# FiLM linear attention, then parallel softmax attention and selective-scan mixing

A Trainium2 kernel in raw Bass, and a series of changes to it. Each change is traced through the code, then its result is given.

The kernel runs raw engine programs: `setup` turns the condition into per-batch scale, shift and gate values, `attend` computes the linear-attention layer and the softmax attention, and `mix` computes the convolution, selective scan, gating and final projection. In `attend` and `mix` every engine has its own `Fori` loop over the 8 batches, and intermediate results pass between the two through DRAM tensors such as `xm_d` and `attn_d`. Matmuls and transposes write fixed PSUM banks, mostly in pairs indexed by `c % 2` or `t % 2`, which the vector and scalar engines read out. Order between engines comes from semaphores; in `attend` and `mix` most of them count up across batches, so a wait there asks for `b` times the per-batch total plus an index. Some dependent vector instructions use `Link`, which makes the engine wait for its own previous instruction.

## The inputs

The reference program's inputs, by name, type and shape:

~~~text
x: float32 [8, 512, 512]
cond_2048: float32 [8, 1024]
mask_BxS_ik0: int32 [8, 512]
L0_cond_norm_scale: float32 [512]
L0_cond_norm_bias: float32 [512]
L0_cond_Wq: float32 [512, 512]
L0_cond_bq: float32 [512]
L0_cond_Wk: float32 [512, 512]
L0_cond_bk: float32 [512]
L0_cond_Wv: float32 [512, 512]
L0_cond_bv: float32 [512]
L0_cond_film_emb_W: float32 [1024, 1024]
L0_cond_film_emb_b: float32 [1024]
L0_cond_film_norm_scale: float32 [512]
L0_cond_film_norm_bias: float32 [512]
L0_cond_film_out_W: float32 [512, 512]
L0_cond_film_out_b: float32 [512]
L1_cond_ln1_g: float32 [512]
L1_cond_ln1_b: float32 [512]
L1_cond_Wqkv: float32 [512, 1536]
L1_cond_bqkv: float32 [1536]
L1_cond_Wproj: float32 [512, 512]
L1_cond_bproj: float32 [512]
L1_cond_W_ada: float32 [1024, 1536]
L1_cond_b_ada: float32 [1536]
L1_cond_W_in: float32 [512, 2048]
L1_cond_W_conv: float32 [1024, 1, 4]
L1_cond_b_conv: float32 [1024]
L1_cond_W_x: float32 [1024, 96]
L1_cond_W_dt: float32 [64, 1024]
L1_cond_b_dt: float32 [1024]
L1_cond_A_log: float32 [1024, 16]
L1_cond_D_param: float32 [1024]
L1_cond_W_out: float32 [1024, 512]
L1_cond_ln2_g: float32 [1024]
L1_cond_ln2_b: float32 [1024]
L1_cond_W_full: float32 [1024, 512]
L1_cond_b_full: float32 [512]
~~~

## The kernel

This version passes the check below. Parts that the changes do not touch are left out, as marked.

~~~python
from contextlib import ExitStack
import numpy as np
import concourse.bass as bass
from concourse import mybir
ALU = mybir.AluOpType
ACT = mybir.ActivationFunctionType
F32 = mybir.dt.float32
I32 = mybir.dt.int32
AX = mybir.AxisListType.X
P = 128
B, T, D, E = 8, 512, 512, 1024
TT, DC, EC = T // P, D // P, E // P
H0, DH0 = 16, 32
H1, DH1 = 8, 64
DI, N, RANK, TAPS = 1024, 16, 64, 4
IC = DI // P
QUAD = 4
XD = RANK + 2 * N
EPS = 1e-5
MASKED = -float(2 ** 100)
VECTORS = [
    ("L0_cond_norm_scale", 0, DC), ("L0_cond_norm_bias", 0, DC), ("L0_cond_bk", 0, DC),
    ("L0_cond_film_norm_scale", 0, DC), ("L0_cond_film_norm_bias", 0, DC),
    ("L1_cond_ln1_g", 0, DC), ("L1_cond_ln1_b", 0, DC), ("L1_cond_bqkv", 0, 2 * DC),
    ("L1_cond_b_conv", 0, IC), ("L1_cond_b_dt", 0, IC), ("L1_cond_D_param", 0, IC),
    ("L1_cond_ln2_g", 0, 2 * DC), ("L1_cond_ln2_b", 0, 2 * DC),
]
COL, NCOL = {}, 0
# ... lines 29 to 32 left out
NCUR = VALID + TT
class Link:
    def __init__(self, eng, sem, per):
        self.eng, self.sem, self.per = eng, sem, per
    def begin(self, b):
        self.base, self.n = b * self.per, 0
    def __call__(self, ins):
        ins.then_inc(self.sem, 1)
        self.n += 1
        self.eng.wait_ge(self.sem, self.base + self.n)
    def end(self):
        assert self.n == self.per, (self.n, self.per)
def build(nc, a, out):
    ctx = ExitStack()
    with ctx:
        def sem(name, c=ctx):
            return c.enter_context(nc.semaphore(name))
        def sb(name, shape, dt=F32, c=ctx):
            return c.enter_context(nc.sbuf_tensor(name, shape, dt))
        x1_d = nc.dram_tensor("x1_d", (B, T, D), F32, kind="Internal").ap()
        xm_d = nc.dram_tensor("xm_d", (B, P, DC, T), F32, kind="Internal").ap()
        attn_d = nc.dram_tensor("attn_d", (B, T, D), F32, kind="Internal").ap()
        gate_d = nc.dram_tensor("gate_d", (B, D), F32, kind="Internal").ap()
        b_d = nc.dram_tensor("b_d", (B, N, T), F32, kind="Internal").ap()
        bank = [ctx.enter_context(nc.psum_tensor(f"bank{i}", [P, 512], F32)) for i in range(8)]
# ... lines 58 to 63 left out
        def col(name, c):
            return cols[:, COL[name] + c:COL[name] + c + 1]
# ... lines 66 to 68 left out
def setup(nc, a, bank, ident, cols, bq8, aneg, convw, per_batch, gate_d):
    ctx = ExitStack()
    with ctx:
        def sem(name):
            return ctx.enter_context(nc.semaphore(name))
        def sb(name, shape, dt=F32):
            return ctx.enter_context(nc.sbuf_tensor(name, shape, dt))
# ... lines 76 to 98 left out
            def _(sp):
                sp.dma_start(cond[:], a["cond_2048"]).then_inc(cond_in, 16)
                for name, first, n in VECTORS:
                    src = a[name][first:first + n * P].rearrange("(c p) -> c p", p=P)
                    sp.dma_start(vecrows[COL[name]:COL[name] + n, :], src).then_inc(vec_in, 16)
                sp.dma_start(maskrows[:], a["mask_BxS_ik0"].rearrange("b (t p) -> (b t) p", p=P)).then_inc(mask_in, 16)
                sp.dma_start(wfilm[:], a["L0_cond_film_emb_W"].rearrange("(c p) n -> p c n", p=P)).then_inc(film_in, 16)
                sp.dma_start(film_bias[:], a["L0_cond_film_emb_b"].rearrange("(o n) -> o n", o=1).to_broadcast([B, 2 * D])).then_inc(film_in, 16)
                sp.wait_ge(rows_done, 5)
                sp.dma_start(gate_d, ada[:, 2 * D:3 * D]).then_inc(gate_out, 16)
                sp.wait_ge(gate_out, 16)
            @block.gpsimd
            def _(pool):
                nc.gpsimd.memset(zeros[:], 0.0).then_inc(zeroed, 1)
                pool.wait_ge(zeroed, 1)
                nc.gpsimd.affine_select(out=ident[:], in_=zeros[:], compare_op=ALU.not_equal, fill=1.0, base=0,
                                        pattern=[[-1, P]], channel_multiplier=1).then_inc(ident_done, 1)
            @block.scalar
            def _(act):
                act.dma_start(aneg[:], a["L1_cond_A_log"].rearrange("(c p) n -> p c n", p=P)).then_inc(par_in, 16)
                act.dma_start(convw[:], a["L1_cond_W_conv"].rearrange("(c p) o k -> p c (o k)", p=P)).then_inc(par_in, 16)
                act.dma_start(wada[:], a["L1_cond_W_ada"].rearrange("(c p) n -> p c n", p=P)).then_inc(ada_in, 16)
                act.dma_start(ada_bias[:], a["L1_cond_b_ada"].rearrange("(o n) -> o n", o=1).to_broadcast([B, 3 * D])).then_inc(ada_in, 16)
                act.wait_ge(cond_in, 16)
                nc.scalar.activation(scond[:], cond[:], ACT.Silu).then_inc(silu_done, 1)
                act.wait_ge(par_in, 32)
                nc.scalar.activation(aneg[:], aneg[:], ACT.Exp).then_inc(a_exp, 1)
            @block.tensor
            def _(pe):
                pe.wait_ge(ident_done, 1)
                pe.wait_ge(vec_in, 16 * len(VECTORS))
                nc.tensor.transpose(bank[0][:, 0:NCOL], vecrows[0:NCOL, :], ident[0:NCOL, 0:NCOL]).then_inc(turned, 1)
                pe.wait_ge(valid_done, 1)
                nc.tensor.transpose(bank[1][:, 0:B * TT], validrows[:], ident[0:B * TT, 0:B * TT]).then_inc(turned, 1)
                pe.wait_ge(silu_done, 1)
                for c in range(EC):
                    last = nc.tensor.transpose(bank[2][:, c * B:(c + 1) * B], scond[:, c * P:(c + 1) * P], ident[0:B, 0:B])
                last.then_inc(turned, 1)
                pe.wait_ge(condT_done, 1)
                for w, arrived, first, n in ((wfilm, film_in, 3, 2), (wada, ada_in, 5, 3)):
                    pe.wait_ge(arrived, 32)
                    for j in range(n):
                        for c in range(EC):
                            last = nc.tensor.matmul(bank[first + j][0:B, :], condT[:, c, :], w[:, c, j * D:(j + 1) * D],
                                                    start=(c == 0), stop=(c == EC - 1))
                        last.then_inc(cond_mm, 1)
                pe.wait_ge(rows_done, 5)
                for i in range(4 * DC):
                    src = film if i < 2 * DC else ada
                    j = i % (2 * DC)
                    last = nc.tensor.transpose(bank[0][:, i * B:(i + 1) * B], src[:, j * P:(j + 1) * P], ident[0:B, 0:B])
                last.then_inc(rows_turned, 1)
            @block.vector
            def _(dve):
                link = Link(dve, own, 100)
                link.begin(0)
                dve.wait_ge(mask_in, 16)
                nc.vector.tensor_scalar(validrows[:], maskrows[:], 1.0, None, ALU.not_equal).then_inc(valid_done, 1)
                dve.wait_ge(turned, 1)
                link(nc.vector.tensor_copy(cols[:], bank[0][:, 0:NCOL]))
                i = COL["L1_cond_bqkv"]
                nc.vector.tensor_scalar(bq8[:], cols[:, i:i + DC], DH1 ** -0.5, None, ALU.mult)
                dve.wait_ge(turned, 2)
                nc.vector.tensor_copy(per_batch[:, :, VALID:VALID + TT], bank[1][:, 0:B * TT].rearrange("p (b t) -> p b t", t=TT))
                dve.wait_ge(turned, 3)
                nc.vector.tensor_copy(condT[:], bank[2][:, 0:EC * B].rearrange("p (c b) -> p c b", b=B)).then_inc(condT_done, 1)
                dve.wait_ge(a_exp, 1)
                nc.vector.tensor_scalar(aneg[:], aneg[:], -1.0, None, ALU.mult)
                for j in range(5):
                    rows, bias, k = (film, film_bias, j) if j < 2 else (ada, ada_bias, j - 2)
                    dve.wait_ge(film_in if j < 2 else ada_in, 32)
                    dve.wait_ge(cond_mm, j + 1)
                    nc.vector.tensor_tensor(rows[:, k * D:(k + 1) * D], bank[3 + j][0:B, :], bias[:, k * D:(k + 1) * D],
                                            ALU.add).then_inc(rows_done, 1)
                dve.wait_ge(rows_turned, 1)
                t = bank[0][:, 0:4 * DC * B].rearrange("p (k c b) -> p k c b", k=4, b=B)
                for i, (g, bb, sc, sh, at_a, at_b) in enumerate((
                        ("L0_cond_film_norm_scale", "L0_cond_film_norm_bias", 0, 1, FILM_A, FILM_B),
                        ("L1_cond_ln1_g", "L1_cond_ln1_b", 3, 2, LN1_A, LN1_B))):
                    link(nc.vector.tensor_scalar(scale1[:, i], t[:, sc], 1.0, None, ALU.add))
                    for at, v in ((at_a, g), (at_b, bb)):
                        for c in range(DC):
                            last = nc.vector.tensor_scalar(per_batch[:, :, at + c], scale1[:, i, c, :],
                                                           cols[:, COL[v] + c:COL[v] + c + 1], None, ALU.mult)
                    link(last)
                    dst = per_batch[:, :, at_b:at_b + DC].rearrange("p b c -> p c b")
                    link(nc.vector.tensor_tensor(dst, dst, t[:, sh], ALU.add))
def attend(nc, a, bank, ident, cols, col, bq8, per_batch, x1_d, xm_d, attn_d):
    ctx = ExitStack()
    with ctx:
        def sem(name):
            return ctx.enter_context(nc.semaphore(name))
        def sb(name, shape, dt=F32):
            return ctx.enter_context(nc.sbuf_tensor(name, shape, dt))
        W = {}
# ... lines 194 to 198 left out
        X = sb("X", [P, TT, D])
        H = sb("H", [P, TT, D])
        NT = sb("NT", [P, DC, T])
        KT = sb("KT", [P, DC, T])
        Q = sb("Q", [P, TT, D])
        QT = sb("QT", [P, DC, T])
        V = sb("V", [P, TT, D])
        ATT = sb("ATT", [P, DC, P])
# ... lines 207 to 213 left out
        XM = sb("XM", [P, DC, T])
        Q2, K2 = sb("Q2", [P, DC, T]), sb("K2", [P, DC, T])
        V2 = sb("V2", [P, TT, D])
        PR = sb("PR", [P, 2, TT, T])
        PT = sb("PT", [P, TT, T])
        nsmax, rsum = sb("nsmax", [P, 2, TT]), sb("rsum", [P, H1, TT])
        rrec = sb("rrec", [P, H1, TT])
        stats = sb("stats", [P, TT, 6])
        mv, rs, rt = sb("mv", [P, TT, 2]), sb("rs", [P, TT]), sb("rt", [P, TT])
        veps, spare = sb("veps", [P, TT]), sb("spare", [P, 1])
        w_in = sem("w_in"); bias_in = sem("bias_in")
        x_in, mask_in = sem("x_in"), sem("mk_in")
        blocks_zero, blocks_done = sem("blocks_zero"), sem("blocks_done")
# ... lines 227 to 243 left out
        O_V, O_PV, O_P = 0, 4, 12
        t1_bank, m1_bank, t2_bank, sc_bank, pt_bank, o_bank = bank[0], bank[1:3], bank[3], bank[4:6], bank[6], bank[7]
        with nc.Block() as block:
            @block.sync
            def _(sp):
                for name in ("Wk", "Wq", "Wv", "film_out_W"):
                    sp.dma_start(W[name][:], a["L0_cond_" + name].rearrange("(c p) n -> p c n", p=P)).then_inc(w_in, 16)
                sp.dma_start(wqkv[:], a["L1_cond_Wqkv"].rearrange("(c p) n -> p c n", p=P)).then_inc(w_in, 16)
                sp.dma_start(wproj[:], a["L1_cond_Wproj"].rearrange("(c p) n -> p c n", p=P)).then_inc(w_in, 16)
                with sp.Fori(0, B) as b:
                    stored, normed = sp.to_reg(b * 16), sp.to_reg(b * TT)
                    sp.wait_ge(x1_out, stored)
                    sp.wait_ge(x1hat, normed)
                    sp.dma_start(X[:], a["x"][b].rearrange("(t p) d -> p t d", p=P)).then_inc(x_in, 16)
                    sp.wait_ge(mbias_done, b)
                    sp.dma_start(mask[:], a["mask_BxS_ik0"][bass.ds(b, 1), :].to_broadcast([P, T])).then_inc(mask_in, 16)
                    sp.wait_ge(m1_done, b * M1 + M1)
                    sp.dma_start(x1_d[b].rearrange("(t p) d -> p t d", p=P), X[:]).then_inc(x1_out, 16)
                    sp.wait_ge(t2_done, b * T2 + T2_X + DC)
                    sp.dma_start(xm_d[b], XM[:]).then_inc(xm_out, 16)
                    sp.wait_ge(o_done, b * O + O)
                    sp.dma_start(attn_d[b].rearrange("(t p) d -> p t d", p=P), H2[:]).then_inc(attn_out, 16)
                sp.wait_ge(x1_out, B * 16)
                sp.wait_ge(xm_out, B * 16)
                sp.wait_ge(attn_out, B * 16)
            @block.gpsimd
            def _(pool):
                nc.gpsimd.memset(blocks[:], 0.0).then_inc(blocks_zero, 1)
                pool.wait_ge(blocks_zero, 1)
                for g in range(P // DH0):
                    s = slice(g * DH0, (g + 1) * DH0)
                    nc.gpsimd.memset(blocks[s, :, s], 1.0).then_inc(blocks_done, 1)
                pool.wait_ge(blocks_done, P // DH0)
                pool.wait_ge(bias_in, 5 * 16)
                with pool.Fori(0, B) as b:
                    pool.wait_ge(t2_done, b * T2)
                    nc.gpsimd.tensor_copy(cur[:], per_batch[:, b, :]).then_inc(cur_done, 1)
                    for t in range(TT):
                        pool.wait_ge(xhat, b * TT + t + 1)
                        nc.gpsimd.tensor_tensor(X[:, t, :], X[:, t, :], bias["film"][:], ALU.add).then_inc(xb_done, 1)
            @block.scalar
            def _(act):
                for k, (name, first) in {"q": ("L0_cond_bq", 0), "v": ("L0_cond_bv", 0), "film": ("L0_cond_film_out_b", 0),
                                         "v1": ("L1_cond_bqkv", 2 * D), "proj": ("L1_cond_bproj", 0)}.items():
                    src = a[name][first:first + D].rearrange("(o n) -> o n", o=1).to_broadcast([P, D])
                    act.dma_start(bias[k][:], src).then_inc(bias_in, 16)
                def inv_std(b, i):
                    act.wait_ge(ln_var, b * 3 + i + 1)
                    nc.scalar.activation(rt[:], veps[:], ACT.Ln).then_inc(ln_ln, 1)
                    act.wait_ge(ln_ln, b * 3 + i + 1)
                    nc.scalar.activation(rs[:], rt[:], ACT.Exp, scale=-0.5).then_inc(ln_r0, 1)
                with act.Fori(0, B) as b:
                    inv_std(b, 0)
                    for c in range(DC):
                        act.wait_ge(t1_full, b * T1 + T1_X + c + 1)
                        nc.scalar.activation(NT[:, c, :], t1_bank[:], ACT.Identity, scale=col("L0_cond_norm_scale", c),
                                             bias=col("L0_cond_norm_bias", c)).then_inc(t1_done, 1)
                    for c in range(DC):
                        act.wait_ge(kmax, b * DC + c + 1)
                        nc.scalar.activation(KT[:, c, :], KT[:, c, :], ACT.Exp, bias=nkmax[:, c:c + 1],
                                             accum_out=kden[:, c:c + 1]).then_inc(kexp, 1)
                    for c in range(DC):
                        act.wait_ge(t1_full, b * T1 + T1_Q + c + 1)
                        nc.scalar.activation(QT[:, c, :], t1_bank[:], ACT.Exp).then_inc(t1_done, 1)
                    act.wait_ge(cur_done, b + 1)
                    for s in range(TT):
# ... lines 310 to 342 left out
            def _(dve):
# ... lines 344 to 362 left out
                with dve.Fori(0, B) as b:
# ... lines 364 to 391 left out
                    for c in range(DC):
                        nc.vector.tensor_scalar(KT[:, c, :], KT[:, c, :], kr[:, c:c + 1], None, ALU.mult).then_inc(knorm, 1)
                    dve.wait_ge(m1_full, b * M1 + M1_ATT + 1)
                    nc.vector.tensor_tensor(ATT[:], m1_bank[0][:].rearrange("p (c e) -> p c e", e=P), blocks[:],
                                            ALU.mult).then_inc(m1_done, 1)
                    dve.wait_ge(m1_full, b * M1 + M1_SUM + 1)
                    nc.vector.reciprocal(qr[:].rearrange("p t h -> p (t h)"), m1_bank[1][:, 0:TT * H0]).then_inc(m1_done, 1)
                    dve.wait_ge(m1_done, b * M1 + M1_SUM + 1)
                    for t in range(TT):
                        dve.wait_ge(m1_full, b * M1 + M1_Y + t + 1)
                        nc.vector.tensor_tensor(Q[:, t, :].rearrange("p (h d) -> p h d", d=DH0),
                                                m1_bank[t % 2][:].rearrange("p (h d) -> p h d", d=DH0),
                                                qr[:, t, :].unsqueeze(2).to_broadcast([P, H0, DH0]), ALU.mult).then_inc(m1_done, 1)
                    dve.wait_ge(m1_done, b * M1 + M1_Y + TT)
                    norm(b, 1, Q, H, yhat)
                    dve.wait_ge(xb_done, b * TT + TT)
                    for t in range(TT):
                        dve.wait_ge(m1_full, b * M1 + M1_F + t + 1)
                        nc.vector.tensor_tensor(X[:, t, :], m1_bank[t % 2][:], X[:, t, :], ALU.add).then_inc(m1_done, 1)
                    dve.wait_ge(m1_done, b * M1 + M1)
                    dve.wait_ge(attn_out, b * 16)
                    norm(b, 2, X, H2, x1hat)
                    for t in range(TT):
                        dve.wait_ge(o_full, b * O + O_V + t + 1)
                        nc.vector.tensor_tensor(V2[:, t, :], o_bank[:], bias["v1"][:], ALU.add).then_inc(o_done, 1)
                    def score_max(h, t):
                        dve.wait_ge(sc_full, b * SC + h * TT + t + 1)
                        nc.vector.tensor_reduce(nsmax[:, h % 2, t:t + 1], sc_bank[t % 2][:], AX, ALU.max, negate=True).then_inc(smax, 1)
                    def head_out(h):
                        dve.wait_ge(pexp, b * SC + (h + 1) * TT)
                        link(nc.vector.reciprocal(rrec[:, h, :], rsum[:, h, :]))
                        dve.wait_ge(o_full, b * O + O_PV + h + 1)
                        nc.vector.tensor_tensor(H2[:, :, h * DH1:(h + 1) * DH1],
                                                o_bank[:, 0:TT * DH1].rearrange("p (t d) -> p t d", d=DH1),
                                                rrec[:, h, :].unsqueeze(2).to_broadcast([P, TT, DH1]), ALU.mult).then_inc(o_done, 1)
                    for t in range(TT):
                        score_max(0, t)
                    dve.wait_ge(t2_full, b * T2 + T2_X + DC)
                    for h in range(H1):
                        for t in range(TT):
                            if h + 1 < H1:
# ... lines 433 to 441 left out
                    for t in range(TT):
                        dve.wait_ge(o_full, b * O + O_P + t + 1)
                        nc.vector.tensor_tensor(H2[:, t, :], o_bank[:], bias["proj"][:], ALU.add).then_inc(o_done, 1)
                    link.end()
            @block.tensor
            def _(pe):
                pe.wait_ge(w_in, 6 * 16)
                pe.wait_ge(blocks_done, P // DH0)
                with pe.Fori(0, B) as b:
                    def turn(dst, src, c):
                        for t in range(TT):
                            last = nc.tensor.transpose(dst[:, t * P:(t + 1) * P], src[:, t, c * P:(c + 1) * P], ident[:])
                        return last
                    def product(dst, lhs, rhs):
                        for c in range(DC):
                            last = nc.tensor.matmul(dst[:], lhs(c), rhs(c), start=(c == 0), stop=(c == DC - 1))
                        return last
                    def m1_free(i):
                        pe.wait_ge(m1_done, b * M1 + max(i - 1, 0))
                    pe.wait_ge(xhat, b * TT + TT)
                    for c in range(DC):
# ... lines 463 to 530 left out
                    for h in range(H1):
# ... lines 532 to 545 left out
                        last.then_inc(o_full, 1)
                    pe.wait_ge(o_done, b * O + O_PV + H1)
                    for c in range(DC):
                        pe.wait_ge(t2_done, b * T2 + T2_O + c)
                        turn(t2_bank, H2, c).then_inc(t2_full, 1)
                    pe.wait_ge(t2_done, b * T2 + T2)
                    for t in range(TT):
                        pe.wait_ge(o_done, b * O + O_P + t)
                        product(o_bank, lambda k: XM[:, k, t * P:(t + 1) * P], lambda k: wproj[:, k, :]).then_inc(o_full, 1)
def mix(nc, a, out, bank, ident, col, aneg, convw, x1_d, xm_d, attn_d, gate_d, b_d):
    ctx = ExitStack()
    with ctx:
        def sem(name):
            return ctx.enter_context(nc.semaphore(name))
        def sb(name, shape, dt=F32):
            return ctx.enter_context(nc.sbuf_tensor(name, shape, dt))
# ... lines 562 to 568 left out
        XM = sb("XM2", [P, DC * T])
        U = sb("U", [P, IC, T])
        DEL = sb("DEL", [P, IC * T])
        DU = sb("DU", [P, IC, T])
        brep = sb("brep", [P, 2, T])
        dA = sb("dA", [P, 2, QUAD, T])
        HS = sb("HS", [P, 2, QUAD, T])
        acc = sb("acc", [P, TT, DI])
        conv = sb("conv", [P, 2, T])
        tmp = sb("tmp", [P, 2, T])
        w1, lnw = sb("w1", [P, 2, T]), sb("lnw", [P, 2, T])
        xdbl = sb("xdbl", [XD, T])
        C = sb("C", [P, TT, N])
        stats = sb("stats2", [P, TT, 2, 6])
        mv, rs, rt, veps = sb("mv2", [P, TT, 2]), sb("rs2", [P, TT]), sb("rt2", [P, TT]), sb("veps2", [P, TT])
        spare = sb("spare2", [P, 1])
        xm = XM[:].rearrange("p (c t) -> p c t", t=T)
# ... lines 586 to 589 left out
        xm_in, x1_in, attn_in = sem("xm_in"), sem("x1_in"), sem("attn_in")
        brep_in = [sem("brep_in0"), sem("brep_in1")]
        b_out, out_done = sem("b_out"), sem("out_done")
        fv_full, fv_done = sem("fv_full"), sem("fv_done")
        fa_full, fa_done = sem("fa_full"), sem("fa_done")
        conv0, u_done = sem("conv0"), sem("u_done")
        sp_abs, sp_exp, sp_w, sp_ln, du_done = sem("sp_abs"), sem("sp_exp"), sem("sp_w"), sem("sp_ln"), sem("du_done")
        acc_zero = sem("acc_zero")
        dA_done, dA_free, dbu_done = sem("dA_done"), sem("dA_free"), sem("dbu_done")
        yt_full, acc_done = sem("yt_full"), sem("acc_done")
        g_done = sem("g_done")
        ln_var, ln_ln, ln_r0, chat = sem("ln2_var"), sem("ln2_ln"), sem("ln2_r0"), sem("chat")
        silu_done, out_ready = sem("silu2_done"), sem("out_ready")
        own = sem("mix_dve")
        FV, FA = 34, 16
        FV_XR, FV_XD, FV_C, FV_DT, FV_Y, FV_O, FV_F = 0, 8, 9, 10, 18, 26, 30
        FA_Z, FA_C = 0, 8
        UNITS = N * IC // QUAD
        BODY = 4
        TURNS = UNITS // BODY
        y_bank, fv_bank, fa_bank = bank[0:4], bank[4:6], bank[6:8]
        with nc.Block() as block:
            @block.sync
            def _(sp):
                sp.dma_start(w_io[:], a["L1_cond_W_in"].rearrange("(c p) n -> p c n", p=P)).then_inc(win_in, 16)
                sp.dma_start(w_x[:], a["L1_cond_W_x"].rearrange("(c p) n -> p c n", p=P)).then_inc(w_in, 16)
                sp.dma_start(w_dt[:], a["L1_cond_W_dt"]).then_inc(w_in, 16)
                with sp.Fori(0, B) as b:
                    sp.wait_ge(out_ready, b * TT)
                    sp.dma_start(XM[:], xm_d[b].rearrange("p c t -> p (c t)")).then_inc(xm_in, 16)
                    sp.dma_start(gate[:], gate_d[bass.ds(b, 1), :].to_broadcast([P, D])).then_inc(gate_in, 16)
                    sp.wait_ge(fv_done, b * FV + FV_XD + 1)
                    sp.dma_start(b_d[b], xdbl[RANK:RANK + N, :]).then_inc(b_out, 16)
                    def load_b(n, slot, turn):
                        sp.dma_start(brep[:, slot, :], b_d[b, bass.ds(n, 1), :].to_broadcast([P, T])).then_inc(brep_in[slot], 16)
                    stored, used = sp.to_reg(b * 16 + 16), sp.to_reg(b * UNITS)
                    sp.wait_ge(b_out, stored)
                    sp.wait_ge(dbu_done, used)
                    for slot in range(2):
                        load_b(slot, slot, 0)
                    with sp.Fori(0, TURNS - 1) as m:
                        for slot in range(2):
                            sp.wait_ge(dbu_done, b * UNITS + m * BODY + 2 * slot + 2)
                            load_b(m * 2 + (2 + slot), slot, m + 1)
                    sp.wait_ge(fa_full, b * FA + FA_Z + IC)
                    sp.dma_start(x1, x1_d[b].rearrange("(t p) d -> p t d", p=P)).then_inc(x1_in, 16)
                    scaled, products = sp.to_reg((b + 1) * UNITS), sp.to_reg((b + 1) * IC)
                    sp.wait_ge(dA_done, scaled)
                    sp.wait_ge(du_done, products)
                    sp.dma_start(comb[:, :, D:2 * D], attn_d[b].rearrange("(t p) d -> p t d", p=P)).then_inc(attn_in, 16)
                    sp.wait_ge(out_ready, (b + 1) * TT)
                    sp.dma_start(out[b].rearrange("(t p) d -> p t d", p=P), acc[:, :, 0:D]).then_inc(out_done, 16)
                sp.wait_ge(out_done, B * 16)
            @block.gpsimd
            def _(pool):
                with pool.Fori(0, B) as b:
                    with pool.Fori(0, TURNS) as m:
                        for i in range(BODY):
                            slot, q = i // 2, i % 2
                            u = b * UNITS + m * BODY + i
                            pool.wait_ge(yt_full, u * TT)
                            if i < 2:
                                pool.wait_ge(du_done, (b + 1) * IC)
                            if q == 0:
                                pool.wait_ge(brep_in[slot], (b * TURNS + m) * 16 + 16)
                            nc.gpsimd.tensor_tensor(HS[:, q], DU[:, q * QUAD:(q + 1) * QUAD, :],
                                                    brep[:, slot, :].unsqueeze(1).to_broadcast([P, QUAD, T]),
                                                    ALU.mult).then_inc(dbu_done, 1)
            @block.scalar
            def _(act):
                act.dma_start(w_out[:], a["L1_cond_W_out"].rearrange("(c p) n -> p c n", p=P)).then_inc(w_in, 16)
                act.dma_start(w_full[:], a["L1_cond_W_full"].rearrange("(c p) n -> p c n", p=P)).then_inc(w_in, 16)
                act.dma_start(bias_full[:], a["L1_cond_b_full"].rearrange("(o n) -> o n", o=1).to_broadcast([P, D])).then_inc(w_in, 16)
                with act.Fori(0, B) as b:
                    for c in range(IC):
                        act.wait_ge(fv_full, b * FV + FV_XR + c + 1)
                        act.wait_ge(u_done, b * IC + max(c - 1, 0))
                        nc.scalar.activation(conv[:, c % 2, :], fv_bank[c % 2][:], ACT.Identity, scale=convw[:, c, TAPS - 1:TAPS],
                                             bias=col("L1_cond_b_conv", c)).then_inc(conv0, 1)
                        if c >= 1:
                            act.wait_ge(fv_done, b * FV + FV_XR + c)
                            nc.scalar.activation(U[:, c - 1, :], conv[:, (c - 1) % 2, :], ACT.Silu).then_inc(u_done, 1)
                    act.wait_ge(fv_done, b * FV + FV_XR + IC)
                    nc.scalar.activation(U[:, IC - 1, :], conv[:, (IC - 1) % 2, :], ACT.Silu).then_inc(u_done, 1)
                    for c in range(IC):
                        s = c % 2
                        act.wait_ge(fv_full, b * FV + FV_DT + c + 1)
                        act.wait_ge(du_done, b * IC + max(c - 1, 0))
                        nc.scalar.activation(tmp[:, s, :], fv_bank[s][:], ACT.Abs, bias=col("L1_cond_b_dt", c)).then_inc(sp_abs, 1)
                        nc.scalar.activation(conv[:, s, :], fv_bank[s][:], ACT.Relu, bias=col("L1_cond_b_dt", c)).then_inc(fv_done, 1)
                        act.wait_ge(sp_abs, b * IC + c + 1)
                        nc.scalar.activation(tmp[:, s, :], tmp[:, s, :], ACT.Exp, scale=-1.0).then_inc(sp_exp, 1)
                        act.wait_ge(sp_exp, b * IC + c + 1)
                        nc.scalar.activation(w1[:, s, :], tmp[:, s, :], ACT.Identity, bias=1.0).then_inc(sp_w, 1)
                        nc.scalar.activation(lnw[:, s, :], tmp[:, s, :], ACT.Ln, bias=1.0).then_inc(sp_ln, 1)
                    act.wait_ge(du_done, (b + 1) * IC)
                    with act.Fori(0, TURNS) as m:
                        for i in range(BODY):
                            q, n = i % 2, m * 2 + i // 2
                            act.wait_ge(dA_free, b * UNITS + m * BODY + i + 1)
                            for j in range(QUAD):
                                c = q * QUAD + j
                                last = nc.scalar.activation(dA[:, q, j, 1:T], delta[:, c, 1:T], ACT.Exp,
                                                            scale=aneg[:, c, bass.ds(n, 1)])
                            last.then_inc(dA_done, 1)
                    for c in range(IC):
                        act.wait_ge(fa_full, b * FA + FA_Z + c + 1)
                        act.wait_ge(g_done, b * IC + max(c - 1, 0))
                        nc.scalar.activation(tmp[:, c % 2, :], fa_bank[c % 2][:], ACT.Silu).then_inc(fa_done, 1)
                    act.wait_ge(ln_var, b + 1)
                    nc.scalar.activation(rt[:], veps[:], ACT.Ln).then_inc(ln_ln, 1)
                    act.wait_ge(ln_ln, b + 1)
                    nc.scalar.activation(rs[:], rt[:], ACT.Exp, scale=-0.5).then_inc(ln_r0, 1)
                    for c in range(2 * DC):
                        act.wait_ge(fa_full, b * FA + FA_C + c + 1)
                        nc.scalar.activation(DU[:, c, :], fa_bank[c % 2][:], ACT.Identity, scale=col("L1_cond_ln2_g", c),
                                             bias=col("L1_cond_ln2_b", c)).then_inc(fa_done, 1)
                    for t in range(TT):
                        act.wait_ge(fv_done, b * FV + FV_F + t + 1)
                        nc.scalar.activation(acc[:, t, 0:D], acc[:, t, 0:D], ACT.Silu).then_inc(silu_done, 1)
            @block.vector
            def _(dve):
                link = Link(dve, own, 5 * IC + 5 + TT)
                for q in range(2):
                    nc.vector.memset(dA[:, q, :, 0:1], 0.0).then_inc(dA_free, 1)
                dve.wait_ge(w_in, 5 * 16)
                with dve.Fori(0, B) as b:
                    link.begin(b)
                    for c in range(IC):
                        dve.wait_ge(conv0, b * IC + c + 1)
                        for k in range(TAPS - 1):
# ... lines 721 to 724 left out
                            if k < TAPS - 2:
                                link(last)
                        last.then_inc(fv_done, 1)
                    dve.wait_ge(fv_full, b * FV + FV_XD + 1)
                    dve.wait_ge(b_out, b * 16)
                    nc.vector.tensor_copy(xdbl[:], fv_bank[0][0:XD, :]).then_inc(fv_done, 1)
                    dve.wait_ge(fv_full, b * FV + FV_C + 1)
                    nc.vector.tensor_copy(C[:], fv_bank[1][:, 0:TT * XD].rearrange("p (t x) -> p t x", x=XD)[:, :, RANK + N:XD]).then_inc(fv_done, 1)
                    for c in range(IC):
                        s = c % 2
                        dve.wait_ge(sp_w, b * IC + c + 1)
                        link(nc.vector.scalar_tensor_tensor(out=w1[:, s, :], in0=w1[:, s, :], scalar=1.0, in1=tmp[:, s, :],
                                                            op0=ALU.subtract, op1=ALU.subtract))
                        dve.wait_ge(sp_ln, b * IC + c + 1)
                        link(nc.vector.tensor_tensor(lnw[:, s, :], lnw[:, s, :], w1[:, s, :], ALU.subtract))
                        dve.wait_ge(fv_done, b * FV + FV_DT + c + 1)
                        link(nc.vector.tensor_tensor(delta[:, c, :], lnw[:, s, :], conv[:, s, :], ALU.add))
                        nc.vector.tensor_tensor(DU[:, c, :], delta[:, c, :], U[:, c, :], ALU.mult).then_inc(du_done, 1)
                    def scan(u, q):
                        dve.wait_ge(dA_done, u + 1)
                        dve.wait_ge(dbu_done, u + 1)
                        h = HS[:, q].rearrange("p j t -> p (j t)")
                        nc.vector.tensor_tensor_scan(h, dA[:, q].rearrange("p j t -> p (j t)"), h, 0.0,
                                                     ALU.mult, ALU.add).then_inc(dA_free, 1)
                    def add(u, n, q):
                        for t in range(TT):
                            dve.wait_ge(yt_full, u * TT + (TT + t + 1))
                            y = acc[:, t, q * QUAD * P:(q + 1) * QUAD * P]
                            nc.vector.scalar_tensor_tensor(out=y, in0=y_bank[t][:], scalar=C[:, t, bass.ds(n, 1)], in1=y,
                                                           op0=ALU.mult, op1=ALU.add).then_inc(acc_done, 1)
                    def turn(m, last):
                        for i in range(BODY):
# ... lines 757 to 759 left out
                            add(u, m * 2 + i // 2, i % 2)
                    dve.wait_ge(out_done, b * 16)
                    nc.vector.memset(acc[:], 0.0).then_inc(acc_zero, 1)
                    dve.wait_ge(acc_zero, b + 1)
                    scan(b * UNITS, 0)
                    with dve.Fori(0, TURNS - 1) as m:
                        turn(m, False)
                    turn(TURNS - 1, True)
                    for c in range(IC):
                        dve.wait_ge(fv_full, b * FV + FV_Y + c + 1)
                        nc.vector.scalar_tensor_tensor(out=U[:, c, :], in0=U[:, c, :], scalar=col("L1_cond_D_param", c),
                                                       in1=fv_bank[c % 2][:], op0=ALU.mult, op1=ALU.add).then_inc(fv_done, 1)
                        dve.wait_ge(fv_done, b * FV + FV_Y + c + 1)
                        dve.wait_ge(fa_done, b * FA + FA_Z + c + 1)
                        nc.vector.tensor_tensor(U[:, c, :], U[:, c, :], tmp[:, c % 2, :], ALU.mult).then_inc(g_done, 1)
                    dve.wait_ge(attn_in, b * 16 + 16)
                    for t in range(TT):
# ... lines 777 to 795 left out
                    for t in range(TT):
                        dve.wait_ge(fv_full, b * FV + FV_F + t + 1)
                        nc.vector.tensor_tensor(acc[:, t, 0:D], fv_bank[t % 2][:], bias_full[:], ALU.add).then_inc(fv_done, 1)
                    dve.wait_ge(gate_in, b * 16 + 16)
                    dve.wait_ge(x1_in, b * 16 + 16)
                    for t in range(TT):
                        dve.wait_ge(silu_done, b * TT + t + 1)
                        link(nc.vector.tensor_tensor(acc[:, t, 0:D], acc[:, t, 0:D], gate[:], ALU.mult))
                        nc.vector.tensor_tensor(acc[:, t, 0:D], acc[:, t, 0:D], x1[:, t, :], ALU.add).then_inc(out_ready, 1)
                    link.end()
            @block.tensor
            def _(pe):
                pe.sem_inc(yt_full, TT)
                pe.wait_ge(win_in, 16)
                pe.wait_ge(w_in, 5 * 16)
                with pe.Fori(0, B) as b:
                    def fv_free(i):
                        pe.wait_ge(fv_done, b * FV + max(i - 1, 0))
                    def fa_free(i):
                        pe.wait_ge(fa_done, b * FA + max(i - 1, 0))
                    def product(dst, lhs, rhs, chunks):
                        for c in range(chunks):
                            last = nc.tensor.matmul(dst, lhs(c), rhs(c), start=(c == 0), stop=(c == chunks - 1))
                        return last
                    pe.wait_ge(xm_in, b * 16 + 16)
                    for c in range(IC):
                        fv_free(FV_XR + c)
                        product(fv_bank[c % 2][:], lambda k: w_io[:, k, c * P:(c + 1) * P], lambda k: xm[:, k, :], DC).then_inc(fv_full, 1)
                    pe.wait_ge(u_done, (b + 1) * IC)
                    fv_free(FV_XD)
                    product(fv_bank[0][0:XD, :], lambda k: w_x[:, k, :], lambda k: U[:, k, :], IC).then_inc(fv_full, 1)
                    pe.wait_ge(fv_done, b * FV + FV_XD + 1)
                    for t in range(TT):
                        last = nc.tensor.transpose(fv_bank[1][:, t * XD:(t + 1) * XD], xdbl[:, t * P:(t + 1) * P], ident[0:XD, 0:XD])
                    last.then_inc(fv_full, 1)
                    for c in range(IC):
                        pe.wait_ge(fv_done, b * FV + (FV_DT if c == 0 else FV_DT + c - 1))
                        nc.tensor.matmul(fv_bank[c % 2][:], w_dt[:, c * P:(c + 1) * P], xdbl[0:RANK, :], start=True, stop=True).then_inc(fv_full, 1)
                    with pe.Fori(0, TURNS) as m:
                        for i in range(BODY):
                            q, u = i % 2, b * UNITS + m * BODY + i
                            pe.wait_ge(dA_free, u + 3)
                            pe.wait_ge(acc_done, u * TT)
                            for t in range(TT):
                                for j in range(QUAD):
                                    last = nc.tensor.transpose(y_bank[t][:, j * P:(j + 1) * P], HS[:, q, j, t * P:(t + 1) * P], ident[:])
                                last.then_inc(yt_full, 1)
                    for c in range(IC):
                        fa_free(FA_Z + c)
                        product(fa_bank[c % 2][:], lambda k: w_io[:, k, DI + c * P:DI + (c + 1) * P], lambda k: xm[:, k, :], DC).then_inc(fa_full, 1)
                        pe.wait_ge(acc_done, (b + 1) * UNITS * TT)
                        fv_free(FV_Y + c)
                        for t in range(TT):
                            last = nc.tensor.transpose(fv_bank[c % 2][:, t * P:(t + 1) * P], acc[:, t, c * P:(c + 1) * P], ident[:])
                        last.then_inc(fv_full, 1)
                    pe.wait_ge(g_done, (b + 1) * IC)
                    for t in range(TT):
                        fv_free(FV_O + t)
                        product(fv_bank[t % 2][:], lambda k: U[:, k, t * P:(t + 1) * P], lambda k: w_out[:, k, :], IC).then_inc(fv_full, 1)
                    pe.wait_ge(chat, (b + 1) * TT)
                    for c in range(2 * DC):
                        fa_free(FA_C + c)
                        for t in range(TT):
                            last = nc.tensor.transpose(fa_bank[c % 2][:, t * P:(t + 1) * P], comb[:, t, c * P:(c + 1) * P], ident[:])
                        last.then_inc(fa_full, 1)
                    pe.wait_ge(fa_done, (b + 1) * FA)
                    for t in range(TT):
                        fv_free(FV_F + t)
                        product(fv_bank[t % 2][:], lambda k: DU[:, k, t * P:(t + 1) * P], lambda k: w_full[:, k, :], 2 * DC).then_inc(fv_full, 1)
_INS = ["x", "cond_2048", "mask_BxS_ik0"] + ["L0_cond_" + k for k in (
    "norm_scale norm_bias Wq bq Wk bk Wv bv film_emb_W film_emb_b film_norm_scale film_norm_bias film_out_W film_out_b").split()] + [
    "L1_cond_" + k for k in ("ln1_g ln1_b Wqkv bqkv Wproj bproj W_ada b_ada W_in W_conv b_conv W_x W_dt b_dt A_log D_param W_out "
                             "ln2_g ln2_b W_full b_full").split()]
def kernel(**inputs):
# ... lines 870 to 875 left out
    for name in _INS:
        v = _np.ascontiguousarray(inputs[name])
        arrays[f"in_{name}"] = v
        aps[name] = nc.dram_tensor(f"in_{name}", v.shape, _mybir.dt.from_np(v.dtype), kind="ExternalInput").ap()
    out = nc.dram_tensor("out", (B, T, D), F32, kind="ExternalOutput").ap()
# ... lines 881 to 884 left out
~~~

## The check

Each version is built for the chip and then run in the instruction-level simulator with its race detector on. The run must end, and the outputs must be finite and agree with the reference within bounds. A version can fail by a data race (a PSUM bank conflict among them), a semaphore race, a deadlock, NaN or inf, wrong values, a read of memory that it has not written, or a refusal by the build. The simulator fills memory that was never written with NaN and refuses most reads of bytes that still belong to an earlier tile.

## Change 1, to the kernel above

~~~diff
--- before.py
+++ after.py
@@ -18,6 +18,7 @@
 XD = RANK + 2 * N
 EPS = 1e-5
 MASKED = -float(2 ** 100)
+SOFTPLUS_LINEAR = 30.0
 VECTORS = [
     ("L0_cond_norm_scale", 0, DC), ("L0_cond_norm_bias", 0, DC), ("L0_cond_bk", 0, DC),
     ("L0_cond_film_norm_scale", 0, DC), ("L0_cond_film_norm_bias", 0, DC),
@@ -593,7 +594,7 @@
         fv_full, fv_done = sem("fv_full"), sem("fv_done")
         fa_full, fa_done = sem("fa_full"), sem("fa_done")
         conv0, u_done = sem("conv0"), sem("u_done")
-        sp_abs, sp_exp, sp_w, sp_ln, du_done = sem("sp_abs"), sem("sp_exp"), sem("sp_w"), sem("sp_ln"), sem("du_done")
+        sp_in, sp_mid, sp_out, du_done = sem("sp_in"), sem("sp_mid"), sem("sp_out"), sem("du_done")
         acc_zero = sem("acc_zero")
         dA_done, dA_free, dbu_done = sem("dA_done"), sem("dA_free"), sem("dbu_done")
         yt_full, acc_done = sem("yt_full"), sem("acc_done")
@@ -672,16 +673,10 @@
                     act.wait_ge(fv_done, b * FV + FV_XR + IC)
                     nc.scalar.activation(U[:, IC - 1, :], conv[:, (IC - 1) % 2, :], ACT.Silu).then_inc(u_done, 1)
                     for c in range(IC):
-                        s = c % 2
-                        act.wait_ge(fv_full, b * FV + FV_DT + c + 1)
-                        act.wait_ge(du_done, b * IC + max(c - 1, 0))
-                        nc.scalar.activation(tmp[:, s, :], fv_bank[s][:], ACT.Abs, bias=col("L1_cond_b_dt", c)).then_inc(sp_abs, 1)
-                        nc.scalar.activation(conv[:, s, :], fv_bank[s][:], ACT.Relu, bias=col("L1_cond_b_dt", c)).then_inc(fv_done, 1)
-                        act.wait_ge(sp_abs, b * IC + c + 1)
-                        nc.scalar.activation(tmp[:, s, :], tmp[:, s, :], ACT.Exp, scale=-1.0).then_inc(sp_exp, 1)
-                        act.wait_ge(sp_exp, b * IC + c + 1)
-                        nc.scalar.activation(w1[:, s, :], tmp[:, s, :], ACT.Identity, bias=1.0).then_inc(sp_w, 1)
-                        nc.scalar.activation(lnw[:, s, :], tmp[:, s, :], ACT.Ln, bias=1.0).then_inc(sp_ln, 1)
+                        act.wait_ge(sp_in, b * IC + c + 1)
+                        nc.scalar.activation(tmp[:, c % 2, :], tmp[:, c % 2, :], ACT.Exp).then_inc(sp_mid, 1)
+                        act.wait_ge(sp_mid, b * IC + c + 1)
+                        nc.scalar.activation(tmp[:, c % 2, :], tmp[:, c % 2, :], ACT.Ln, bias=1.0).then_inc(sp_out, 1)
                     act.wait_ge(du_done, (b + 1) * IC)
                     with act.Fori(0, TURNS) as m:
                         for i in range(BODY):
@@ -709,7 +704,7 @@
                         nc.scalar.activation(acc[:, t, 0:D], acc[:, t, 0:D], ACT.Silu).then_inc(silu_done, 1)
             @block.vector
             def _(dve):
-                link = Link(dve, own, 5 * IC + 5 + TT)
+                link = Link(dve, own, 2 * IC + 5 + TT)
                 for q in range(2):
                     nc.vector.memset(dA[:, q, :, 0:1], 0.0).then_inc(dA_free, 1)
                 dve.wait_ge(w_in, 5 * 16)
@@ -730,16 +725,21 @@
                     nc.vector.tensor_copy(xdbl[:], fv_bank[0][0:XD, :]).then_inc(fv_done, 1)
                     dve.wait_ge(fv_full, b * FV + FV_C + 1)
                     nc.vector.tensor_copy(C[:], fv_bank[1][:, 0:TT * XD].rearrange("p (t x) -> p t x", x=XD)[:, :, RANK + N:XD]).then_inc(fv_done, 1)
+                    def delta_in(c):
+                        dve.wait_ge(fv_full, b * FV + FV_DT + c + 1)
+                        nc.vector.tensor_scalar(tmp[:, c % 2, :], fv_bank[c % 2][:], col("L1_cond_b_dt", c), SOFTPLUS_LINEAR,
+                                                ALU.add, ALU.min).then_inc(sp_in, 1)
+                    def delta_out(c):
+                        dve.wait_ge(sp_out, b * IC + c + 1)
+                        nc.vector.scalar_tensor_tensor(out=delta[:, c, :], in0=fv_bank[c % 2][:], scalar=col("L1_cond_b_dt", c),
+                                                       in1=tmp[:, c % 2, :], op0=ALU.add, op1=ALU.max).then_inc(fv_done, 1)
+                        dve.wait_ge(fv_done, b * FV + FV_DT + c + 1)
+                        nc.vector.tensor_tensor(DU[:, c, :], delta[:, c, :], U[:, c, :], ALU.mult).then_inc(du_done, 1)
                     for c in range(IC):
-                        s = c % 2
-                        dve.wait_ge(sp_w, b * IC + c + 1)
-                        link(nc.vector.scalar_tensor_tensor(out=w1[:, s, :], in0=w1[:, s, :], scalar=1.0, in1=tmp[:, s, :],
-                                                            op0=ALU.subtract, op1=ALU.subtract))
-                        dve.wait_ge(sp_ln, b * IC + c + 1)
-                        link(nc.vector.tensor_tensor(lnw[:, s, :], lnw[:, s, :], w1[:, s, :], ALU.subtract))
-                        dve.wait_ge(fv_done, b * FV + FV_DT + c + 1)
-                        link(nc.vector.tensor_tensor(delta[:, c, :], lnw[:, s, :], conv[:, s, :], ALU.add))
-                        nc.vector.tensor_tensor(DU[:, c, :], delta[:, c, :], U[:, c, :], ALU.mult).then_inc(du_done, 1)
+                        delta_in(c)
+                        if c >= 1:
+                            delta_out(c - 1)
+                    delta_out(IC - 1)
                     def scan(u, q):
                         dve.wait_ge(dA_done, u + 1)
                         dve.wait_ge(dbu_done, u + 1)
@@ -829,7 +829,7 @@
                         last = nc.tensor.transpose(fv_bank[1][:, t * XD:(t + 1) * XD], xdbl[:, t * P:(t + 1) * P], ident[0:XD, 0:XD])
                     last.then_inc(fv_full, 1)
                     for c in range(IC):
-                        pe.wait_ge(fv_done, b * FV + (FV_DT if c == 0 else FV_DT + c - 1))
+                        fv_free(FV_DT + c)
                         nc.tensor.matmul(fv_bank[c % 2][:], w_dt[:, c * P:(c + 1) * P], xdbl[0:RANK, :], start=True, stop=True).then_inc(fv_full, 1)
                     with pe.Fori(0, TURNS) as m:
                         for i in range(BODY):
~~~

The softplus that yields `delta` becomes a clamp in `delta_in`, Exp and Ln on the scalar engine, and a max in `delta_out`, with new semaphores and `fv_free(FV_DT + c)` before each matmul. Two things are to be checked: whether `fv_done` protects each `fv_bank` slot until its last reader has finished, and whether each `tmp` slot is free before `delta_in` writes it.

Before the softplus a batch raises `fv_done` ten times: eight convolution chunks, the `xdbl` copy and the `C` copy. `fv_free(FV_DT + c)` waits for `b * FV + 9 + c`. At `c == 0` that is the copy out of `fv_bank[0]`, at `c == 1` the copy out of `fv_bank[1]`, and from `c == 2` on the increment of `delta_out(c - 2)`. That instruction reads the slot last, because its `sp_out` wait stands behind Ln, Exp and the `sp_in` of `delta_in(c - 2)`. Each slot is drained before its matmul, and `delta_out(0)` needs only matmuls 0 and 1, so no circle forms.

`tmp[:, c % 2, :]` is last read by `delta_out(c - 2)`. `delta_in(c)` waits for the `fv_full` of matmul `c`, which itself waited for that `delta_out`. For `c` of 0 and 1 the last readers are the previous batch's `g_done` multiplies; the tensor engine awaits all eight before later products whose `fv_full` the vector engine awaits. Three `link` calls per `c` leave, matching `2 * IC + 5 + TT`.

Verdict: it passes the check.

Result: the version passed the check.

## Change 2, on top of change 1

~~~diff
--- before.py
+++ after.py
@@ -218,7 +218,7 @@
         PR = sb("PR", [P, 2, TT, T])
         PT = sb("PT", [P, TT, T])
         nsmax, rsum = sb("nsmax", [P, 2, TT]), sb("rsum", [P, H1, TT])
-        rrec = sb("rrec", [P, H1, TT])
+        rrec = sb("rrec", [P, TT])
         stats = sb("stats", [P, TT, 6])
         mv, rs, rt = sb("mv", [P, TT, 2]), sb("rs", [P, TT]), sb("rt", [P, TT])
         veps, spare = sb("veps", [P, TT]), sb("spare", [P, 1])
@@ -274,7 +274,6 @@
                 for g in range(P // DH0):
                     s = slice(g * DH0, (g + 1) * DH0)
                     nc.gpsimd.memset(blocks[s, :, s], 1.0).then_inc(blocks_done, 1)
-                pool.wait_ge(blocks_done, P // DH0)
                 pool.wait_ge(bias_in, 5 * 16)
                 with pool.Fori(0, B) as b:
                     pool.wait_ge(t2_done, b * T2)
@@ -420,11 +419,11 @@
                         nc.vector.tensor_reduce(nsmax[:, h % 2, t:t + 1], sc_bank[t % 2][:], AX, ALU.max, negate=True).then_inc(smax, 1)
                     def head_out(h):
                         dve.wait_ge(pexp, b * SC + (h + 1) * TT)
-                        link(nc.vector.reciprocal(rrec[:, h, :], rsum[:, h, :]))
+                        link(nc.vector.reciprocal(rrec[:], rsum[:, h, :]))
                         dve.wait_ge(o_full, b * O + O_PV + h + 1)
                         nc.vector.tensor_tensor(H2[:, :, h * DH1:(h + 1) * DH1],
                                                 o_bank[:, 0:TT * DH1].rearrange("p (t d) -> p t d", d=DH1),
-                                                rrec[:, h, :].unsqueeze(2).to_broadcast([P, TT, DH1]), ALU.mult).then_inc(o_done, 1)
+                                                rrec[:].unsqueeze(2).to_broadcast([P, TT, DH1]), ALU.mult).then_inc(o_done, 1)
                     for t in range(TT):
                         score_max(0, t)
                     dve.wait_ge(t2_full, b * T2 + T2_X + DC)
@@ -577,7 +576,6 @@
         acc = sb("acc", [P, TT, DI])
         conv = sb("conv", [P, 2, T])
         tmp = sb("tmp", [P, 2, T])
-        w1, lnw = sb("w1", [P, 2, T]), sb("lnw", [P, 2, T])
         xdbl = sb("xdbl", [XD, T])
         C = sb("C", [P, TT, N])
         stats = sb("stats2", [P, TT, 2, 6])
@@ -664,7 +662,6 @@
                 with act.Fori(0, B) as b:
                     for c in range(IC):
                         act.wait_ge(fv_full, b * FV + FV_XR + c + 1)
-                        act.wait_ge(u_done, b * IC + max(c - 1, 0))
                         nc.scalar.activation(conv[:, c % 2, :], fv_bank[c % 2][:], ACT.Identity, scale=convw[:, c, TAPS - 1:TAPS],
                                              bias=col("L1_cond_b_conv", c)).then_inc(conv0, 1)
                         if c >= 1:
~~~

The change shrinks `rrec` to one head, deletes `w1` and `lnw`, and drops the gpsimd wait on `blocks_done` and the scalar wait on `u_done` before the `conv` write. Two things are to be checked: whether each `conv` slot has been read by its Silu before it is overwritten, and whether each `head_out` multiply has read `rrec` before the next reciprocal replaces it.

On the scalar queue the Silu of chunk 0 reads `conv` slot 0, and the next instruction, the Identity at `c == 2`, writes it. Its remaining wait, `fv_full`, does not count Silu, so that slot is unprotected. In `head_out` the reciprocal waits on `pexp`, while the earlier multiply raises `o_done`, so nothing in `head_out` protects `rrec` either.

A third place comes earlier. Pool clears `blocks` and awaits that, then issues four memsets of 32 partitions, `blocks[s, :, s]`. Now only `bias_in`, which counts DMAs, and `t2_done` at 0 precede `nc.gpsimd.tensor_copy(cur[:], per_batch[:, b, :])`. The Trainium skill's GPSIMD page says that a Q7 core starts the next instruction once its own share is done. It gives core `k` partitions `16k` to `16k + 15` of every instruction. Counted from the instruction's first partition, core 0 takes partitions 32 to 47 in the memset at `g == 1`, and core 2 takes them in the 128-partition copy. Core 2 may write there while core 0 still does, a race even between different buffers. It is met first, in Pool's first batch; `rrec` is reused in the later head loop and `conv` in `mix`.

Verdict: it fails with a data race.

Result: the version failed with a data race.

~~~text
RaceCondition: Serialization hazard (Pool instruction with Q7 core 0 writing SBUF partitions 32-47 then Pool instruction with Q7 core 2 writing SBUF partitions 32-47): the earlier instruction is Pool instruction #10 and engine Pool is only synchronized with Pool instructions through #8 when the current instruction issues; two Q7 cores both reading, or both writing, the same 16 SBUF partitions at the same time can corrupt data and hang the Pool engine (seen on trn2 hardware). Make the Pool engine wait for the earlier instruction's completion before it issues the current one.
Earlier instruction:
I-292 :  PL Memset out=[dt.float32@blocks_set+16416:[[512, 32], [128, 4], [1, 32]]] mode=Const constant=1065353216  update:S[blocks_done]++1
Current instruction:
[cut]
~~~

## Change 3, on top of change 1

~~~diff
--- before.py
+++ after.py
@@ -577,7 +577,6 @@
         acc = sb("acc", [P, TT, DI])
         conv = sb("conv", [P, 2, T])
         tmp = sb("tmp", [P, 2, T])
-        w1, lnw = sb("w1", [P, 2, T]), sb("lnw", [P, 2, T])
         xdbl = sb("xdbl", [XD, T])
         C = sb("C", [P, TT, N])
         stats = sb("stats2", [P, TT, 2, 6])
@@ -829,7 +828,7 @@
                         last = nc.tensor.transpose(fv_bank[1][:, t * XD:(t + 1) * XD], xdbl[:, t * P:(t + 1) * P], ident[0:XD, 0:XD])
                     last.then_inc(fv_full, 1)
                     for c in range(IC):
-                        fv_free(FV_DT + c)
+                        pe.wait_ge(fv_done, b * FV + (FV_DT if c == 0 else FV_DT + c - 1))
                         nc.tensor.matmul(fv_bank[c % 2][:], w_dt[:, c * P:(c + 1) * P], xdbl[0:RANK, :], start=True, stop=True).then_inc(fv_full, 1)
                     with pe.Fori(0, TURNS) as m:
                         for i in range(BODY):
~~~

The change deletes the buffers `w1` and `lnw` and replaces `fv_free(FV_DT + c)` before the `w_dt` matmuls with an explicit wait on `fv_done`. Two things are to be checked: whether the count `FV_DT` awaited at `c == 0` is reached without any matmul that follows that wait, and whether no instruction left in `mix` uses `w1` or `lnw`.

At `c == 0` the tensor engine now waits for `fv_done` at `b * FV + 10`. The vector engine raises it eight times in the convolution loop, once with the `xdbl` copy and once with the `C` copy, which makes ten. The `C` copy waits for `fv_full` at `b * FV + FV_C + 1`, raised by the last of the four `xdbl` transposes, and those stand before the new wait in the tensor program. No `w_dt` matmul is needed for the ten, so the wait ends. For `c >= 1` the count is `FV_DT + c - 1`, the number `fv_free` used: 10 at `c == 1`, and from `c == 2` on the increment of `delta_out(c - 2)`, the last reader of that bank. `delta_out(c - 2)` stands behind `delta_in(c - 1)`, which needs matmul `c - 1` only.

In the printed lines `w1` and `lnw` served the earlier softplus alone. In the version it starts from, Exp and Ln work in place on `tmp`, and `delta_in` and `delta_out` name `tmp`, `fv_bank` and `delta`. The deletion removes two 4 KiB rows per partition that no printed instruction touches.

Verdict: it passes the check.

Result: the version passed the check.

## Change 4, on top of change 1

~~~diff
--- before.py
+++ after.py
@@ -577,7 +577,6 @@
         acc = sb("acc", [P, TT, DI])
         conv = sb("conv", [P, 2, T])
         tmp = sb("tmp", [P, 2, T])
-        w1, lnw = sb("w1", [P, 2, T]), sb("lnw", [P, 2, T])
         xdbl = sb("xdbl", [XD, T])
         C = sb("C", [P, TT, N])
         stats = sb("stats2", [P, TT, 2, 6])
@@ -644,13 +643,14 @@
             @block.gpsimd
             def _(pool):
                 with pool.Fori(0, B) as b:
+                    pool.wait_ge(out_done, b * 16)
+                    nc.gpsimd.memset(acc[:], 0.0).then_inc(acc_zero, 1)
+                    pool.wait_ge(du_done, (b + 1) * IC)
                     with pool.Fori(0, TURNS) as m:
                         for i in range(BODY):
                             slot, q = i // 2, i % 2
                             u = b * UNITS + m * BODY + i
                             pool.wait_ge(yt_full, u * TT)
-                            if i < 2:
-                                pool.wait_ge(du_done, (b + 1) * IC)
                             if q == 0:
                                 pool.wait_ge(brep_in[slot], (b * TURNS + m) * 16 + 16)
                             nc.gpsimd.tensor_tensor(HS[:, q], DU[:, q * QUAD:(q + 1) * QUAD, :],
~~~

The change deletes `w1` and `lnw`, adds a gpsimd memset of `acc` that increments `acc_zero` in each batch, and moves the gpsimd `du_done` wait ahead of the turn loop. Two things are to be checked: whether that memset is ordered against every vector-engine access to `acc`, and whether `acc_zero` at `b + 1` means that `acc` is cleared for batch `b`.

The new `nc.gpsimd.memset(acc[:], 0.0)` stands behind `pool.wait_ge(out_done, b * 16)`. The vector engine keeps its own `nc.vector.memset(acc[:], 0.0)` behind `dve.wait_ge(out_done, b * 16)`. In batch 0 both waits ask for 0 and hold nothing back. The Pool memset signals through `acc_zero` alone, and `dve.wait_ge(acc_zero, b + 1)` comes after the vector memset. The waits printed ahead of it, among them `conv0`, `fv_full`, `b_out` and `sp_out`, are raised by the scalar engine, the tensor engine, DMAs and the vector engine itself. Two engines therefore write all of `acc` with no order between them: a race of write against write.

`acc_zero` now rises twice per batch, while the vector engine asks for `b + 1`. In batch 0 the count of 1 can come from the Pool memset while the vector memset is still running, and in batch 1 the 2 asked for is already there from batch 0. The count no longer means that `acc` is cleared. This second fault is met after the first, because the vector memset issues ahead of that wait.

Verdict: it fails with a data race.

Result: the version failed with a data race.

~~~text
RaceCondition: Single-core race (core 0)
WRITE(acc) without proper synchronization with prior op WRITE(acc) which is Pool instruction #61, but this WRITE is only synchronized with Pool instructions through #60.
Prior Instruction I-2240 :  PL Memset wait:S[out_done]>=R[Pool_tmp_2237] out=[dt.float32@acc_set:[[4096, 128], [1, 4096]]] mode=Const constant=0  update:S[acc_zero]++1
Current Instruction I-2837 : DVE Memset wait:S[out_done]>=R[DVE_tmp_2764] out=[dt.float32@acc_set:[[4096, 128], [1, 4096]]] mode=Const constant=0  update:S[acc_zero]++1
~~~

## Change 5, on top of change 1

~~~diff
--- before.py
+++ after.py
@@ -577,7 +577,6 @@
         acc = sb("acc", [P, TT, DI])
         conv = sb("conv", [P, 2, T])
         tmp = sb("tmp", [P, 2, T])
-        w1, lnw = sb("w1", [P, 2, T]), sb("lnw", [P, 2, T])
         xdbl = sb("xdbl", [XD, T])
         C = sb("C", [P, TT, N])
         stats = sb("stats2", [P, TT, 2, 6])
@@ -634,7 +633,7 @@
                             load_b(m * 2 + (2 + slot), slot, m + 1)
                     sp.wait_ge(fa_full, b * FA + FA_Z + IC)
                     sp.dma_start(x1, x1_d[b].rearrange("(t p) d -> p t d", p=P)).then_inc(x1_in, 16)
-                    scaled, products = sp.to_reg((b + 1) * UNITS), sp.to_reg((b + 1) * IC)
+                    scaled, products = sp.snap((b + 1) * UNITS), sp.snap((b + 1) * IC)
                     sp.wait_ge(dA_done, scaled)
                     sp.wait_ge(du_done, products)
                     sp.dma_start(comb[:, :, D:2 * D], attn_d[b].rearrange("(t p) d -> p t d", p=P)).then_inc(attn_in, 16)
@@ -664,7 +663,6 @@
                 with act.Fori(0, B) as b:
                     for c in range(IC):
                         act.wait_ge(fv_full, b * FV + FV_XR + c + 1)
-                        act.wait_ge(u_done, b * IC + max(c - 1, 0))
                         nc.scalar.activation(conv[:, c % 2, :], fv_bank[c % 2][:], ACT.Identity, scale=convw[:, c, TAPS - 1:TAPS],
                                              bias=col("L1_cond_b_conv", c)).then_inc(conv0, 1)
                         if c >= 1:
~~~

The change deletes `w1` and `lnw`, makes `scaled` and `products` with `sp.snap` instead of `sp.to_reg`, and drops the `u_done` wait before the `conv` write. Two things are to be checked: whether both snapped values build within the sync engine's registers and hold the current batch's counts, and whether each `conv` slot has been read by its Silu before it is overwritten.

`scaled` and `products` are formed inside the loop over `b`, from `(b + 1) * UNITS` and `(b + 1) * IC`, immediately ahead of the two waits that use them. `snap` fixes the value at that point in each trip, so the counts are 32 and 8 per finished batch, and there are two named values as there were with `to_reg`. This place holds.

`conv` has two slots. The scalar program runs Identity into slot 0, Identity into slot 1, Silu of chunk 0 out of slot 0, then at `c == 2` Identity into slot 0 again. The Silu raises `u_done`. The one wait left before the third Identity is `fv_full` at `b * FV + 3`. Matmul 2 raises that, and it waited for `fv_done` at `b * FV + 1`, the vector engine's convolution of chunk 0, which the Silu awaits as well. The count can thus be reached before the Silu has started. The two activations are neighbours on the queue, and the Trainium skill's ScalarE page says that back-to-back ACTIVATEs overlap. The overwrite of slot 0 is unordered against the Silu's read: a data race.

Verdict: it fails with a data race.

Result: the version failed with a data race.

~~~text
RaceCondition: Single-core race (core 0)
WRITE(conv) without proper synchronization with prior op READ(conv) which is Activation instruction #609, but this WRITE is only synchronized with Activation instructions through #607.
Prior Instruction I-2311 : ACT Activation wait:S[fv_done]>=R[Activation_tmp_2302] out=[dt.float32@U_set:[[4096, 128], [1, 512]]] in=[dt.float32@conv_set:[[1024, 128], [1, 512]], 0, 1, 0] func=ActivationFunctionType.Silu  update:S[u_done]++1
Current Instruction I-2315 : ACT Activation wait:S[fv_full]>=R[Activation_tmp_2312] out=[dt.float32@conv_set:[[1024, 128], [1, 512]]] in=[dt.float32@bank4_set:[[512, 128], [1, 512]], dt.float32@cols_set+38:[[76, 128], [1, 1]], dt.float32@convw_set+11:[[32, 128], [1, 1]], 0] func=ActivationFunctionType.Identity  update:S[conv0]++1
  Fi
~~~

## Change 6, on top of change 1

~~~diff
--- before.py
+++ after.py
@@ -218,7 +218,7 @@
         PR = sb("PR", [P, 2, TT, T])
         PT = sb("PT", [P, TT, T])
         nsmax, rsum = sb("nsmax", [P, 2, TT]), sb("rsum", [P, H1, TT])
-        rrec = sb("rrec", [P, H1, TT])
+        rrec = sb("rrec", [P, TT])
         stats = sb("stats", [P, TT, 6])
         mv, rs, rt = sb("mv", [P, TT, 2]), sb("rs", [P, TT]), sb("rt", [P, TT])
         veps, spare = sb("veps", [P, TT]), sb("spare", [P, 1])
@@ -420,11 +420,11 @@
                         nc.vector.tensor_reduce(nsmax[:, h % 2, t:t + 1], sc_bank[t % 2][:], AX, ALU.max, negate=True).then_inc(smax, 1)
                     def head_out(h):
                         dve.wait_ge(pexp, b * SC + (h + 1) * TT)
-                        link(nc.vector.reciprocal(rrec[:, h, :], rsum[:, h, :]))
+                        link(nc.vector.reciprocal(rrec[:], rsum[:, h, :]))
                         dve.wait_ge(o_full, b * O + O_PV + h + 1)
                         nc.vector.tensor_tensor(H2[:, :, h * DH1:(h + 1) * DH1],
                                                 o_bank[:, 0:TT * DH1].rearrange("p (t d) -> p t d", d=DH1),
-                                                rrec[:, h, :].unsqueeze(2).to_broadcast([P, TT, DH1]), ALU.mult).then_inc(o_done, 1)
+                                                rrec[:].unsqueeze(2).to_broadcast([P, TT, DH1]), ALU.mult).then_inc(o_done, 1)
                     for t in range(TT):
                         score_max(0, t)
                     dve.wait_ge(t2_full, b * T2 + T2_X + DC)
@@ -577,7 +577,6 @@
         acc = sb("acc", [P, TT, DI])
         conv = sb("conv", [P, 2, T])
         tmp = sb("tmp", [P, 2, T])
-        w1, lnw = sb("w1", [P, 2, T]), sb("lnw", [P, 2, T])
         xdbl = sb("xdbl", [XD, T])
         C = sb("C", [P, TT, N])
         stats = sb("stats2", [P, TT, 2, 6])
~~~

The change shrinks `rrec` from one row per head to a single row that all heads share, and deletes the buffers `w1` and `lnw`. Two things are to be checked: whether each multiply into `H2` in `head_out` has read `rrec` before the next head's reciprocal overwrites it, and whether no instruction left in `mix` uses `w1` or `lnw`.

`head_out` writes `rrec[:]` with a reciprocal, awaits it through `link`, waits for `o_full`, and multiplies into `H2` reading `rrec[:]`. The multiply raises `o_done`. The next call begins with `dve.wait_ge(pexp, b * SC + (h + 1) * TT)`, a count of four per head that the multiply does not raise, and then issues the next reciprocal. The `o_full` wait comes only behind that reciprocal, and `link` counts the reciprocals, not the multiplies.

With `rrec[:, h, :]` the eight heads wrote eight different rows, so head `h + 1` never touched what the multiply of head `h` reads. Now both use the same four values per partition. Queue order does not close the gap: the Trainium skill's VectorE page calls the drain between vector instructions a start-to-start gap and no data-visibility fence. No wait in `head_out` ahead of the reciprocal counts the earlier multiply that reads `rrec`.

`w1` and `lnw` served the earlier softplus; `delta_in` and `delta_out` use `tmp` and `delta` instead, so their deletion touches no printed instruction. The shared `rrec` remains a data race.

Verdict: it fails with a data race.

Result: the version failed with a data race.

~~~text
RaceCondition: Single-core race (core 0)
WRITE(rrec) without proper synchronization with prior op READ(rrec) which is DVE instruction #205, but this WRITE is only synchronized with DVE instructions through #204.
Prior Instruction I-1175 : DVE TensorTensor wait:S[o_full]>=R[DVE_tmp_1158] out=[dt.float32@H2_set+384:[[2048, 128], [512, 4], [1, 64]]] in=[dt.float32@bank7_set:[[512, 128], [1, 256]], dt.float32@rrec_set:[[4, 128], [1, 4], [0, 64]]] op=AluOpType.mult  update:S[o_done]++1
Current Instruction I-1177 : DVE Reciprocal wait:S[pexp]>=R[DVE_tmp_1145] out=[dt.float32@rrec_set:[[4, 128], [1, 4]]] in=[dt.float32@rsum_set+28:[[32, 128], [1, 4]]]  update:S[attend_dve]++1
~~~
